# A change to a kernel

A Trainium2 kernel in raw Bass. Each change is traced through the code before it is run; then its result is given, and at the end why.

## The inputs

From the reference program:

~~~python
kernel_name = 'mk_decoder_postln_d1_seqx_r4_380f62'
~~~

The reference program's inputs, by name, type and shape:

~~~text
x: float32 [4, 512, 1024]
ctx_1024: float32 [4, 64, 256]
mask_SxS2_ff0: float32 [512, 64]
L0_attn_w_q_down: float32 [1024, 384]
L0_attn_w_q_up_nope: float32 [384, 4096]
L0_attn_w_q_up_rope: float32 [384, 2048]
L0_attn_w_kv_down: float32 [1024, 128]
L0_attn_w_k_rope: float32 [1024, 64]
L0_attn_w_uk: float32 [4096, 128]
L0_attn_w_uv: float32 [4096, 128]
L0_attn_w_out: float32 [4096, 1024]
L0_ffn_w_gate: float32 [512, 1024]
L0_ffn_s_wgate: float32 [512]
L0_ffn_w_up: float32 [512, 1024]
L0_ffn_s_wup: float32 [512]
L0_ffn_w_down: float32 [1024, 512]
L0_ffn_s_wdown: float32 [1024]
L0_ffn_inv_gate: float32 [1024]
L0_ffn_inv_up: float32 [1024]
L0_ffn_inv_inter: float32 [512]
~~~

## The kernel

This version passes the check below. Parts that the changes do not touch are left out, as marked.

~~~python
from contextlib import ExitStack
import concourse.bass as bass
from concourse import mybir
F32 = mybir.dt.float32
F32R = mybir.dt.float32r
BF16 = mybir.dt.bfloat16
ALU = mybir.AluOpType
ACT = mybir.ActivationFunctionType
AX = mybir.AxisListType.X
P = 128
BATCHES, SEQ, DM = 4, 512, 1024
ROWS = BATCHES * SEQ
HEADS, QL, KVL, DN, DR = 32, 384, 128, 128, 64
KQ = QL // P
KX = DM // P
# ... lines 16 to 28 left out
NB = ROWS // P
XHEADS, GROUPS, CTX, XD = 32, 8, 64, 32
REP = XHEADS // GROUPS
XCOL = REP * CTX
VCOL = 2 * XD + 2
# ... lines 34 to 60 left out
    def turn(self, pair, n, what, back=0):
# ... lines 62 to 65 left out
        before = sum(uses_of(j, bank) for j in range(-3, m))
# ... lines 67 to 71 left out
def decoder_program(nc, x, xT, wdn, wqp, wqr, wvp, rope_tab, ident_in, cmask_in, ctx_in, ctxT, mask4, wg_in, wu_in, wd_in,
                    inv_g, inv_u, inv_i, s_g, s_u, s_d, out):
    y_dram = nc.dram_tensor("y_dram", (NB, P, DM), F32, kind="Internal").ap()
    y_half = y_dram.rearrange("(a b) p d -> a p b d", a=HALVES)
    x2_dram = nc.dram_tensor("x2_dram", (NB, P, DM), F32, kind="Internal").ap()
    ctx = ExitStack()
    sem = lambda name: ctx.enter_context(nc.semaphore(name))
# ... lines 79 to 90 left out
    with ctx:
        ident = sb("ident", [P, P], F32)
# ... lines 93 to 125 left out
        ps = ctx.enter_context(nc.psum_tensor("ps", [P, 8, SEQ], F32))
# ... lines 127 to 150 left out
        with nc.Block() as block:
            @block.sync
            def _(sp):
                sp.dma_start(ident[:], ident_in).then_inc(s_const, 16)
# ... lines 155 to 159 left out
        with nc.Fori(0, HALVES) as half:
# ... lines 161 to 163 left out
            with nc.Block() as block:
# ... lines 165 to 174 left out
                def _(act):
                    act.wait_ge(s_wdn, at(16, 16))
                    nc.scalar.copy(w_dn[0][:], w_raw[:]).then_inc(w_hi, 1)
                    for b in range(HALF_B):
# ... lines 179 to 181 left out
                        nc.scalar.copy(x_s[0][:], x_raw[:]).then_inc(x_hi, 1)
                        for m in range(OUTS):
                            act.wait_ge(proj_done, at(OUTS * HALF_B, OUTS * b + m + 1))
                            if m < KQ:
                                nc.scalar.activation(cq[0][:, b, m, :], ps[:, m, :], ACT.Copy, scale=SCALE).then_inc(proj_hi, 1)
                            elif m == KQ:
                                nc.scalar.copy(kvT[0][:, b, :], ps[:, m, :]).then_inc(proj_hi, 1)
                                if b:
                                    act.wait_ge(kvT_done, at(HALF_B, b))
                                nc.scalar.copy(kvf[:], ps[:, m, :]).then_inc(kvf_done, 1)
# ... lines 192 to 199 left out
                        nc.scalar.copy(kv[0][:, b, :, :], ps[:, OUTS, :].rearrange("p (j r) -> p j r", j=SB)).then_inc(kv_hi, 1)
                        act.wait_ge(kr_sum, at(HALF_B, b + 1))
                        nc.scalar.copy(kr[0][:, b, :], r_sum[:]).then_inc(kr_hi, 1)
                @block.vector
                def _(dve):
                    def lo(dst, src, hi, done):
                        nc.vector.tensor_tensor(dst, src, hi.bitcast(F32), ALU.subtract).then_inc(done, 1)
                    dve.wait_ge(w_hi, at(1, 1))
                    lo(w_dn[1][:], w_raw[:], w_dn[0][:], w_lo)
                    for b in range(HALF_B):
                        dve.wait_ge(x_hi, at(HALF_B, b + 1))
                        lo(x_s[1][:], x_raw[:], x_s[0][:], x_lo)
                        for m in range(OUTS - 1):
# ... lines 213 to 216 left out
                            else:
                                nc.vector.scalar_tensor_tensor(out=cq[1][:, b, m, :], in0=ps[:, m, :], scalar=SCALE,
                                                               in1=cq[0][:, b, m, :].bitcast(F32), op0=ALU.mult,
                                                               op1=ALU.subtract).then_inc(proj_lo, 1)
# ... lines 221 to 224 left out
                        nc.vector.tensor_tensor(r_sum[:], ps[:, OUTS - 1, :], cos[:], ALU.mult).then_inc(kr_cos, 1)
# ... lines 226 to 230 left out
                def _(pool):
                    for b in range(HALF_B):
                        pool.wait_ge(kr_turn, at(HALF_B, b + 1))
                        nc.gpsimd.tensor_tensor(r_turn[:], r_turn[:], sin[:], ALU.mult).then_inc(kr_sin, 1)
                        pool.wait_ge(kr_sin, at(HALF_B, b + 1))
                        pool.wait_ge(kr_cos, at(HALF_B, b + 1))
                        nc.gpsimd.tensor_tensor(r_sum[:], r_sum[:], r_turn[:], ALU.add).then_inc(kr_sum, 1)
# ... lines 238 to 273 left out
            with nc.Block() as block:
                @block.sync
                def _(sp):
                    def step(pair, s, n):
                        if s == 1 and n // 4 + 1 < PAIRS:
                            if n >= 0:
                                sp.wait_ge(wabs_ready, at(2 * PAIRS, 2 * pair + 2))
                                sp.wait_ge(wqr_split, at(PAIRS, pair + 1))
                            sp.dma_start(wq_raw[:], wqp[pair + 1]).then_inc(s_wq, 16)
                            sp.dma_start(wqr_raw[:], wqr[pair + 1]).then_inc(s_wqr, 16)
                        if s == 0 and n < STEPS:
                            if n >= 4:
                                sp.wait_ge(wvo_ready, at(4 * PAIRS, 4 * pair))
                            sp.dma_start(wv_raw[:], wvp[pair]).then_inc(s_wv, 16)
                    segments(sp, step)
                @block.tensor
                def _(pe):
# ... lines 291 to 295 left out
                    def step(pair, s, n):
# ... lines 297 to 345 left out
                        if 0 <= n < STEPS:
                            bank = claim(pair, n, "av")
                            for j in range(SB):
                                pe.wait_ge(pT_lo, count(pair, s, 3, 0, (1, 2, 3, 3)[j]))
                                for c, (ki, pi) in enumerate(((0, 0), (0, 1), (1, 0))):
                                    last = nc.tensor.matmul(ps[:, PB0 + bank, P * j:SEQ], kv[ki][:, b, j, :],
                                                            pT[pi][:, TCOL[j]:TCOL[j] + TLEN[j]],
                                                            start=(j == 0 and c == 0), stop=(j == SB - 1 and c == 2))
                            last.then_inc(filled[bank], 1)
                        if s in (1, 2):
# ... lines 356 to 362 left out
                            if 0 <= n < STEPS:
                                pe.wait_ge(s_wv, at(16 * PAIRS, 16 * (pair + 1)))
                                c0 = KVL + SEQ * (s - 1)
                                for hh in range(2):
                                    nc.tensor.matmul(ps[:, TB0 + 1 + hh, :], wv_raw[:, hh, 0:KVL], wv_raw[:, hh, c0:c0 + SEQ],
                                                     start=True, stop=True).then_inc(wvo_ready, 1)
                        if 2 <= n < STEPS + 2:
                            bo = (b + 1) % 2
                            for i in range(SB):
                                bank = claim(pair, n, f"wo{i}")
                                for hh in range(2):
                                    for c, (oi, wi) in enumerate(((0, 0), (0, 1), (1, 0))):
                                        last = nc.tensor.matmul(ps[:, PB0 + bank, :], outT[oi][:, bo, hh, P * i:P * i + P],
                                                                wvo[wi][:, hh, SEQ * h:SEQ * h + SEQ],
                                                                start=(hh == 0 and c == 0), stop=(hh == 1 and c == 2))
                                last.then_inc(filled[bank], 1)
                    segments(pe, step)
                @block.scalar
                def _(act):
# ... lines 382 to 385 left out
                    def step(pair, s, n):
                        h, b = s % 2, s // 2
                        if 0 <= n < STEPS:
                            for bank in range(3):
                                c, w = TSPAN[bank]
                                act.wait_ge(pT_ready, count(pair, s, 3, 0, bank + 1))
                                nc.scalar.copy(pT[0][:, c:c + w], ps[:, TB0 + bank, 0:w]).then_inc(pT_hi, 1)
                        if 0 <= n + 2 < STEPS:
                            nc.scalar.copy(qlat[0][:, h, :], full(pair, n, "q")).then_inc(q_hi, 1)
                            if h == 0:
# ... lines 396 to 398 left out
                                nc.scalar.copy(r_raw[:], src).then_inc(rot_raw, 1)
                        for k, i in enumerate(ORDER):
                            if k == 2 and 0 <= n < STEPS:
                                nc.scalar.copy(outT[0][:, b, h, :], full(pair, n, "av")).then_inc(av_hi, 1)
                            if 0 <= n + 1 < STEPS:
# ... lines 404 to 408 left out
                                nc.scalar.activation(prob[:, PCOL[i]:PCOL[i] + P * (i + 1)], ps[:, bk, c0:c0 + P * (i + 1)],
                                                     ACT.Exp, bias=nmax[:, i:i + 1],
                                                     accum_out=rsum[:, i:i + 1]).then_inc(exp_done, 1)
                        if 0 <= n + 2 < STEPS and h == 0:
                            act.wait_ge(rot_raw, at(STEPS // 2, pair * 2 + s // 2 + 2))
                            for q in range(4):
                                o = q ^ 1
                                last = nc.scalar.copy(r_turn[32 * q:32 * q + 32, :], r_raw[32 * o:32 * o + 32, :])
                            last.then_inc(rot_turn, 1)
                        if s in (1, 2):
                            if n // 4 + 1 < PAIRS:
                                act.wait_ge(wabs_ready, at(2 * PAIRS, 2 * pair + 2 + s))
                                nc.scalar.copy(wabs[0][:, s - 1, :, :], ps[:, TB0, 0:QL].rearrange(
                                    "p (k r) -> p k r", k=KQ)).then_inc(wabs_hi, 1)
                            if 0 <= n < STEPS:
                                for hh in range(2):
                                    act.wait_ge(wvo_ready, at(4 * PAIRS, 4 * pair + 2 * s - 1 + hh))
                                    nc.scalar.copy(wvo[0][:, hh, SEQ * (s - 1):SEQ * s], ps[:, TB0 + 1 + hh, :]).then_inc(wvo_hi, 1)
                        if 0 <= n + 1 < STEPS:
                            for k, i in enumerate(ORDER):
# ... lines 429 to 431 left out
                                nc.scalar.activation(prob[:, c:c + w], prob[:, c:c + w], ACT.Copy,
                                                     scale=rinv[:, i:i + 1]).then_inc(norm_done, 1)
                        if 0 <= n + 2 < STEPS and h == 0:
                            act.wait_ge(rot_sum, at(STEPS // 2, pair * 2 + s // 2 + 2))
                            for hh in range(2):
                                r = slice(64 * hh, 64 * hh + 64)
                                nc.scalar.copy(q_rope[r, hh, :], r_sum[r, :]).then_inc(rot_hi, 1)
                        if s == 1 and n // 4 + 1 < PAIRS:
# ... lines 440 to 444 left out
                            nc.scalar.copy(wqrs[0][:], wqr_raw[:]).then_inc(wqr_hi, 1)
                    segments(act, step)
                @block.vector
                def _(dve):
                    def lo(dst, src, hi, done):
                        nc.vector.tensor_tensor(dst, src, hi.bitcast(F32), ALU.subtract).then_inc(done, 1)
                    def step(pair, s, n):
                        h, b = s % 2, s // 2
                        if 0 <= n < STEPS:
                            for bank in range(3):
                                c, w = TSPAN[bank]
                                dve.wait_ge(pT_hi, count(pair, s, 3, 0, bank + 1))
                                lo(pT[1][:, c:c + w], ps[:, TB0 + bank, 0:w], pT[0][:, c:c + w], pT_lo)
                        if 0 <= n + 2 < STEPS:
                            bank, v, _ = T.turn(pair, n, "q")
                            dve.wait_ge(q_hi, count(pair, s, 1, 2, 1))
                            lo(qlat[1][:, h, :], ps[:, PB0 + bank, :], qlat[0][:, h, :], drained[bank])
                            if h == 0:
# ... lines 463 to 466 left out
                                nc.vector.tensor_tensor(r_sum[:], ps[:, PB0 + bank, :], cos[:], ALU.mult).then_inc(drained[bank], 1)
                        if 0 <= n + 1 < STEPS:
                            for k, i in enumerate(ORDER):
# ... lines 470 to 473 left out
                                nc.vector.tensor_tensor(diag, diag, cmask[:], ALU.add).then_inc(masked, 1)
# ... lines 475 to 477 left out
                                nc.vector.tensor_reduce(nmax[:, i:i + 1], ps[:, bk, c0:c0 + w], AX, ALU.max,
                                                        negate=True).then_inc(neg_max, 1)
                        if 0 <= n < STEPS:
                            bank, v, _ = T.turn(pair, n, "av")
                            dve.wait_ge(av_hi, count(pair, s, 1, 0, 1))
                            lo(outT[1][:, b, h, :], ps[:, PB0 + bank, :], outT[0][:, b, h, :], drained[bank])
# ... lines 484 to 488 left out
                        def add_out(i):
# ... lines 490 to 494 left out
                            dst = y[:, SB * bo + i, SEQ * h:SEQ * h + SEQ]
                            nc.vector.tensor_tensor(dst, ps[:, PB0 + bank, :], dst, ALU.add).then_inc(drained[bank], 1)
# ... lines 497 to 499 left out
                        for i in range(SB):
                            if has_out:
                                add_out(i)
                            if i == 0 and prep_q:
                                dve.wait_ge(wabs_hi, at(2 * PAIRS, pair * 2 + 2 + s))
                                lo(wabs[1][:, s - 1, :, :], ps[:, TB0, 0:QL].rearrange("p (k r) -> p k r", k=KQ),
                                   wabs[0][:, s - 1, :, :], wabs_lo)
                            if i in (1, 2) and prep_o:
                                hh = i - 1
                                cs = slice(SEQ * (s - 1), SEQ * s)
                                dve.wait_ge(wvo_hi, at(4 * PAIRS, pair * 4 + 2 * (s - 1) + hh + 1))
                                lo(wvo[1][:, hh, cs], ps[:, TB0 + 1 + hh, :], wvo[0][:, hh, cs], wvo_lo)
                        if 0 <= n + 2 < STEPS and h == 0:
                            dve.wait_ge(rot_hi, at(STEPS, (pair * 2 + s // 2 + 1) * 2 + 2))
                            for hh in range(2):
                                r, o = slice(64 * hh, 64 * hh + 64), slice(64 - 64 * hh, 128 - 64 * hh)
                                lo(q_rope[o, hh, :], r_sum[r, :], q_rope[r, hh, :], rot_lo)
                    segments(dve, step)
                @block.gpsimd
                def _(pool):
                    def step(pair, s, n):
                        h, b = s % 2, s // 2
                        if 0 <= n + 2 < STEPS and h == 0:
                            pool.wait_ge(rot_turn, at(STEPS // 2, pair * 2 + s // 2 + 2))
                            nc.gpsimd.tensor_tensor(r_turn[:], r_turn[:], sin[:], ALU.mult).then_inc(rot_sin, 1)
                            pool.wait_ge(rot_sin, at(STEPS // 2, pair * 2 + s // 2 + 2))
                            bank, v, _ = T.turn(pair, n, "rope")
                            pool.wait_ge(drained[bank], v)
                            nc.gpsimd.tensor_tensor(r_sum[:], r_sum[:], r_turn[:], ALU.add).then_inc(rot_sum, 1)
                        if s == 1 and n // 4 + 1 < PAIRS:
                            pool.wait_ge(wqr_hi, at(PAIRS, pair + 2))
                            nc.gpsimd.tensor_tensor(wqrs[1][:], wqr_raw[:], wqrs[0][:].bitcast(F32),
                                                    ALU.subtract).then_inc(wqr_split, 1)
                    segments(pool, step)
# ... lines 534 to 542 left out
        kb = [sb(f"kb{i}", [P, BATCHES, GROUPS, XCOL], F32R) for i in range(2)]
        vb = [sb(f"vb{i}", [P, BATCHES, GROUPS, VCOL], F32R) for i in range(2)]
        stage_c = place["at"]
        kb_raw = sb("kb_raw", [P, BATCHES, GROUPS, XCOL], F32)
        vb_raw = sb("vb_raw", [P, BATCHES, GROUPS, VCOL], F32)
        place["at"] = stage_c
        yin = sb("yin", [P, 2, DM], F32)
        mk = sb("mk", [P, 2, CTX], F32)
        x1 = sb("x1", [P, 4, DM], F32)
        x1T = [sb(f"x1T{i}", [P, KX, P], F32R) for i in range(2)]
        lg = sb("lg", [P, 2, XHEADS * CTX], F32)
        xpT = [sb(f"xpT{i}", [P, XHEADS // 2, P], F32R) for i in range(2)]
        av = sb("av", [P, DM], F32)
        x2o = sb("x2o", [P, 2, DM], F32)
        mx = sb("mx", [P, 2, XHEADS], F32)
        rs = sb("rs", [P, XHEADS], F32)
        halfneg, carry = sb("halfneg", [P, 1], F32), sb("carry", [P, 1], F32)
        st1, st2 = sb("st1", [P, 2, 6], F32), sb("st2", [P, 2, 6], F32)
        mv1, mv2 = sb("mv1", [P, 2], F32), sb("mv2", [P, 2], F32)
        ve1, ve2 = sb("ve1", [P, 1], F32), sb("ve2", [P, 1], F32)
        rstd1, rstd2 = sb("rstd1", [P, 1], F32), sb("rstd2", [P, 1], F32)
        kv_zero, kv_raw, kbv_hi, kbv_lo, vb_zero = (sem(s) for s in ("kv_zero", "kv_raw", "kbv_hi", "kbv_lo", "vb_zero"))
        with nc.Block() as block:
            @block.vector
            def _(dve):
# ... lines 568 to 573 left out
                nc.vector.tensor_tensor(kb[1][:], kb_raw[:], kb[0][:].bitcast(F32), ALU.subtract).then_inc(kbv_lo, 1)
                dve.wait_ge(kbv_hi, 2)
                nc.vector.tensor_tensor(vb[1][:], vb_raw[:], vb[0][:].bitcast(F32), ALU.subtract).then_inc(kbv_lo, 1)
                nc.vector.memset(halfneg[:], -0.5).then_inc(kbv_lo, 1)
            @block.sync
            def _(sp):
                sp.wait_ge(kv_zero, 3)
                for b in range(BATCHES):
                    for r in range(REP):
                        sp.dma_start(kb_raw[XD * r:XD * r + XD, b, :, CTX * r:CTX * r + CTX],
                                     ctxT[b].rearrange("(g d) t -> d g t", d=XD)).then_inc(kv_raw, 16)
                    for k in range(2):
                        sp.dma_start(vb_raw[CTX * k:CTX * k + CTX, b, :, XD * k:XD * k + XD],
                                     ctx_in[b].rearrange("t (g d) -> t g d", d=XD)).then_inc(kv_raw, 16)
            @block.scalar
            def _(act):
                act.wait_ge(kv_raw, 16 * BATCHES * (REP + 2))
                nc.scalar.copy(kb[0][:], kb_raw[:]).then_inc(kbv_hi, 1)
                nc.scalar.copy(vb[0][:], vb_raw[:]).then_inc(kbv_hi, 1)
        y_ld = [sem("y_ld0"), sem("y_ld1")]
        a_stat, a_mean, a_var, a_rstd, a_x1 = (sem(s) for s in ("a_stat", "a_mean", "a_var", "a_rstd", "a_x1"))
        x1T_done, x1T_hi, x1T_lo = sem("x1T_done"), sem("x1T_hi"), sem("x1T_lo")
        xs_done, xs_out, xmask, xmax, xsub, xexp = (sem(s) for s in ("xs_done", "xs_out", "xmask", "xmax", "xsub", "xexp"))
        xpT_done, xpT_hi, xpT_lo = sem("xpT_done"), sem("xpT_hi"), sem("xpT_lo")
# ... lines 598 to 604 stand in the diff
                step(0, s, s)
# ... lines 606 to 710 stand in the diff
                def lo(dst, src, hi, done):
                    nc.vector.tensor_tensor(dst, src, hi.bitcast(F32), ALU.subtract).then_inc(done, 1)
                def stats(src, st, mv, ve, s_stat, s_mean, s_var, n):
                    for k in range(2):
                        last = nc.vector.bn_stats(st[:, k, :], src[:, SEQ * k:SEQ * k + SEQ])
                    last.then_inc(s_stat, 1)
                    dve.wait_ge(s_stat, n + 1)
                    nc.vector.tensor_scalar(carry[:], halfneg[:], 1.0, None, ALU.mult)
                    nc.vector.bn_aggr(mv[:], st[:].rearrange("p a b -> p (a b)")).then_inc(s_mean, 1)
                    dve.wait_ge(s_mean, n + 1)
# ... lines 721 to 759 stand in the diff
                            dve.wait_ge(xav_done, n * 3 + v + 1)
# ... lines 761 to 774 stand in the diff
                                rs[:, 2 * at0:2 * at0 + 2 * w].rearrange("p (k h) -> p k h", h=2).unsqueeze(3).broadcast_to(
# ... lines 776 to 807 stand in the diff
        wd = [sb(f"wd{i}", [P, KF, DM], F32R) for i in range(2)]
        stage_f = place["at"]
        w3_raw = [sb(f"w3_raw{i}", [P, KX * FF], F32) for i in range(3)]
        place["at"] = stage_f
        bc_g, bc_u = sb("bc_g", [P, DM], F32), sb("bc_u", [P, DM], F32)
        bc_i, bc_sg, bc_su = (sb(n, [P, FF], F32) for n in ("bc_i", "bc_sg", "bc_su"))
        bc_sd = sb("bc_sd", [P, DM], F32)
        x2 = sb("x2", [P, 4, DM], F32)
        xb = sb("xb", [P, DM], BF16)
        qg, qu = sb("qg", [P, DM], F32), sb("qu", [P, DM], F32)
        qgT, quT = sb("qgT", [P, KX, P], F32R), sb("quT", [P, KX, P], F32R)
        gate, up, eg = (sb(n, [P, FF], F32) for n in ("gate", "up", "eg"))
        ib = sb("ib", [P, FF], BF16)
        qi = sb("qi", [P, FF], F32)
        qiT = sb("qiT", [P, KF, P], F32R)
        o = sb("o", [P, DM], F32)
        fo = sb("fo", [P, 2, DM], F32)
        amax_g, amax_u, amax_i = (sb(n, [P, 1], F32) for n in ("amax_g", "amax_u", "amax_i"))
        sc_g, sc_u = sb("sc_g", [P, 2], F32), sb("sc_u", [P, 2], F32)
        sc_i = sb("sc_i", [P, 2], F32)
        rg, ru, ri = (sb(n, [P, 1], F32) for n in ("rg", "ru", "ri"))
        halfneg2, carry2 = sb("halfneg2", [P, 1], F32), sb("carry2", [P, 1], F32)
        st3, mv3, ve3, rstd3 = sb("st3", [P, 2, 6], F32), sb("mv3", [P, 2], F32), sb("ve3", [P, 1], F32), sb("rstd3", [P, 1], F32)
        w3_ld, w3_hi, w3_lo, bc_ld = sem("w3_ld"), sem("w3_hi"), sem("w3_lo"), sem("bc_ld")
        with nc.Block() as block:
            @block.sync
            def _(sp):
                for i, w in enumerate((wg_in, wu_in, wd_in)):
# ... lines 836 to 841 left out
            def _(act):
                act.wait_ge(w3_ld, 48)
                for i, w in enumerate((wg, wu, wd)):
                    nc.scalar.copy(w[0][:].rearrange("p a b -> p (a b)"), w3_raw[i][:]).then_inc(w3_hi, 1)
            @block.vector
            def _(dve):
                for i, w in enumerate((wg, wu, wd)):
                    dve.wait_ge(w3_hi, i + 1)
                    nc.vector.tensor_tensor(w[1][:].rearrange("p a b -> p (a b)"), w3_raw[i][:],
                                            w[0][:].rearrange("p a b -> p (a b)").bitcast(F32), ALU.subtract).then_inc(w3_lo, 1)
# ... lines 852 to 862 left out
        with nc.Block() as block:
            @block.sync
            def _(sp):
                def fetch(t, s, ts):
                    if ts >= 4:
                        sp.wait_ge(f_res, t - 3)
                    sp.dma_start(x2[:, s, :], x2_dram[t]).then_inc(x2_ld[s], 16)
                def step(r, s, ts):
                    t = 4 * r + s
                    if live(ts, 0):
                        fetch(t, s, ts)
                    if live(ts, 3):
                        sp.wait_ge(l_out, t - 2)
                        sp.dma_start(out[t - 3], fo[:, (s + 1) % 2, :]).then_inc(out_st[(s + 1) % 2], 16)
                iterations(sp, step, 3)
                sp.wait_ge(out_st[0], 8 * NB)
                sp.wait_ge(out_st[1], 8 * NB)
            @block.tensor
            def _(pe):
                def turn(dst_bank, src, done, width):
                    for k in range(width // P):
                        last = nc.tensor.transpose(ps[:, dst_bank + k // 4, P * (k % 4):P * (k % 4) + P], src[:, P * k:P * k + P], ident[:])
                        if k % 4 == 3:
                            last.then_inc(done, 1)
                def product(bank, xT_, w, chunks, c0):
                    for k in range(chunks):
                        for i in range(2):
                            last = nc.tensor.matmul(ps[:, bank, :], xT_[:, k, :], w[i][:, k, c0:c0 + SEQ],
                                                    start=(k == 0 and i == 0), stop=(k == chunks - 1 and i == 1))
                    return last
                def step(r, s, ts):
                    t = 4 * r + s
                    if live(ts, 1):
                        n = t - 1
                        pe.wait_ge(f_qg, n + 1)
                        turn(0, qg, f_tg, DM)
                        pe.wait_ge(f_qu, n + 1)
                        turn(2, qu, f_tu, DM)
                    if live(ts, 2):
                        pe.wait_ge(f_qi, t - 1)
                        turn(5, qi, f_ti, FF)
                    if live(ts, 1):
                        n = t - 1
                        pe.wait_ge(f_eg, 2 * n + 2)
                        if ts > 1:
                            pe.wait_ge(f_g, n)
                        product(4, qgT, wg, KX, 0).then_inc(f_gate, 1)
                        pe.wait_ge(f_eu, 2 * n + 2)
                        if ts > 1:
                            pe.wait_ge(f_ei, n)
                        product(5, quT, wu, KX, 0).then_inc(f_up, 1)
                    if live(ts, 2):
                        n = t - 2
                        pe.wait_ge(f_ei, n + 1)
                        if ts > 2:
                            pe.wait_ge(f_o, n)
                        product(6, qiT, wd, KF, 0)
                        product(7, qiT, wd, KF, SEQ).then_inc(f_down, 1)
                iterations(pe, step, 2)
            @block.scalar
            def _(act):
                def step(r, s, ts):
                    t = 4 * r + s
                    if live(ts, 1):
                        n = t - 1
                        for k in range(2):
                            act.wait_ge(f_tg, 2 * n + k + 1)
                            nc.scalar.activation(qgT[:, 4 * k:4 * k + 4, :], ps[:, k, :].rearrange("p (a b) -> p a b", a=4),
                                                 ACT.Copy, bias=-MAGIC).then_inc(f_eg, 1)
                    if live(ts, 0):
                        act.wait_ge(x2_ld[s], (t - s) * 4 + 16)
                        if ts > 0:
                            act.wait_ge(f_xu, t)
                        nc.scalar.copy(xb[:], x2[:, s, :]).then_inc(f_xb, 1)
                    if live(ts, 2):
                        n = t - 2
                        act.wait_ge(f_ti, n + 1)
                        nc.scalar.activation(qiT[:], ps[:, 5, :].rearrange("p (a b) -> p a b", a=4), ACT.Copy,
                                             bias=-MAGIC).then_inc(f_ei, 1)
                    if live(ts, 1):
                        n = t - 1
                        act.wait_ge(f_g, n + 1)
                        if ts > 1:
                            act.wait_ge(f_sil, n)
                        nc.scalar.activation(eg[:], gate[:], ACT.Exp, scale=-1.0).then_inc(f_exp, 1)
                iterations(act, step, 2)
            @block.vector
            def _(dve):
                def quantise(src, amax, sc, rec, s_amax, s_sc, s_rec, s_q, n):
                    nc.vector.tensor_reduce(amax[:], src[:], AX, ALU.max, apply_absolute_value=True).then_inc(s_amax, 1)
                    dve.wait_ge(s_amax, n + 1)
                    nc.vector.tensor_scalar(sc, amax[:], 1.0 / QMAX, 1e-8, ALU.mult, ALU.max).then_inc(s_sc, 1)
# ... lines 955 to 957 left out
                    nc.vector.tensor_scalar(src[:], src[:], rec[:], MAGIC, ALU.mult, ALU.add).then_inc(s_q, 1)
                def step(r, s, ts):
                    t = 4 * r + s
                    if live(ts, 1):
                        n = t - 1
                        for k in range(2):
                            dve.wait_ge(f_tu, 2 * n + k + 1)
                            nc.vector.tensor_scalar(quT[:, 4 * k:4 * k + 4, :], ps[:, 2 + k, :].rearrange("p (a b) -> p a b", a=4),
                                                    MAGIC, None, ALU.subtract).then_inc(f_eu, 1)
# ... lines 967 to 969 left out
                    if live(ts, 1):
                        dve.wait_ge(f_gate, t)
                        nc.vector.scalar_tensor_tensor(out=gate[:], in0=ps[:, 4, :], scalar=sc_g[:, (s + 1) % 2:(s + 1) % 2 + 1],
                                                       in1=bc_sg[:], op0=ALU.mult, op1=ALU.mult).then_inc(f_g, 1)
# ... lines 974 to 976 left out
                    if live(ts, 1):
                        n = t - 1
                        dve.wait_ge(f_exp, t)
                        nc.vector.tensor_scalar(eg[:], eg[:], 1.0, None, ALU.add).then_inc(f_1, 1)
# ... lines 981 to 983 left out
                        nc.vector.scalar_tensor_tensor(out=up[:], in0=ps[:, 5, :], scalar=sc_u[:, (s + 1) % 2:(s + 1) % 2 + 1],
                                                       in1=bc_su[:], op0=ALU.mult, op1=ALU.mult).then_inc(f_u, 1)
                        dve.wait_ge(f_r, t)
                        nc.vector.tensor_tensor(eg[:], gate[:], eg[:], ALU.mult).then_inc(f_sil, 1)
                        dve.wait_ge(f_sil, t)
                        dve.wait_ge(f_u, t)
                        nc.vector.tensor_tensor(up[:], eg[:], up[:], ALU.mult).then_inc(f_int, 1)
# ... lines 991 to 997 left out
                    if live(ts, 2):
# ... lines 999 to 1002 left out
                        for k in range(2):
                            cs = slice(SEQ * k, SEQ * k + SEQ)
                            last = nc.vector.scalar_tensor_tensor(out=o[:, cs], in0=ps[:, 6 + k, :],
                                                                  scalar=sc_i[:, s % 2:s % 2 + 1], in1=bc_sd[:, cs],
                                                                  op0=ALU.mult, op1=ALU.mult)
                        last.then_inc(f_o, 1)
                    if live(ts, 2):
                        n = t - 2
                        dve.wait_ge(f_res, n + 1)
                        for k in range(2):
                            last = nc.vector.bn_stats(st3[:, k, :], o[:, SEQ * k:SEQ * k + SEQ])
                        last.then_inc(l_stat, 1)
                        dve.wait_ge(l_stat, n + 1)
                        nc.vector.tensor_scalar(carry2[:], rg[:], 1.0, None, ALU.mult)
                        nc.vector.bn_aggr(mv3[:], st3[:].rearrange("p a b -> p (a b)")).then_inc(l_mean, 1)
                        dve.wait_ge(l_mean, n + 1)
                        nc.vector.tensor_scalar(ve3[:], mv3[:, 1:2], EPS, None, ALU.add).then_inc(l_var, 1)
# ... lines 1020 to 1022 left out
                        nc.vector.tensor_scalar(fo[:, s % 2, :], o[:], mv3[:, 0:1], rstd3[:], ALU.subtract,
                                                ALU.mult).then_inc(l_out, 1)
                iterations(dve, step, 2)
            @block.gpsimd
            def _(pool):
                nc.gpsimd.memset(halfneg2[:], -0.5).then_inc(f_small, 1)
                pool.wait_ge(f_small, 1)
                def step(r, s, ts):
                    t = 4 * r + s
                    if live(ts, 0):
                        if ts > 0:
                            pool.wait_ge(f_tg, 2 * t)
                        pool.wait_ge(f_xb, t + 1)
                        nc.gpsimd.tensor_tensor(qg[:], xb[:], bc_g[:], ALU.mult).then_inc(f_xg, 1)
                        if ts > 0:
                            pool.wait_ge(f_tu, 2 * t)
                        nc.gpsimd.tensor_tensor(qu[:], xb[:], bc_u[:], ALU.mult).then_inc(f_xu, 1)
                    if live(ts, 1):
                        n = t - 1
                        pool.wait_ge(f_ib, n + 1)
                        if ts > 1:
                            pool.wait_ge(f_ti, n)
                        nc.gpsimd.tensor_tensor(qi[:], ib[:], bc_i[:], ALU.mult).then_inc(f_xi, 1)
                    if live(ts, 2):
                        n = t - 2
                        pool.wait_ge(f_o, n + 1)
                        nc.gpsimd.tensor_tensor(o[:], o[:], x2[:, (s + 2) % 4, :], ALU.add).then_inc(f_res, 1)
                        pool.wait_ge(l_var, n + 1)
                        nc.gpsimd.tensor_tensor(rstd3[:], ve3[:], halfneg2[:], ALU.pow).then_inc(l_rstd, 1)
                iterations(pool, step, 2)
def kernel(**inputs):
# ... lines 1054 to 1084 left out
    lay["mask4"] = c(np.tile(g["mask_SxS2_ff0"], (BATCHES, 1)).reshape(NB, P, CTX))
# ... lines 1086 to 1097 left out
~~~

## The check

Each version is built for the chip and then run in the instruction-level simulator with its race detector on. The run must end, and the outputs must be finite and agree with the reference within bounds. A version can fail by a data race, a semaphore race, a deadlock, NaN or inf, wrong values, a read of memory that it has not written, or a refusal by the build. The simulator fills memory that was never written with NaN and refuses most reads of bytes that still belong to an earlier tile. The race detector takes semaphore waits and drains, with what follows from them, as order. Queue order serves between TensorE's matmuls and transposes, except in the row-tile case below; on another engine it does not order a compute instruction's write after an earlier compute instruction's read, whatever the distance. It also counts as data races, when nothing orders them, two engines on one PSUM bank and 32-partition quadrant, reads included; two matmuls from different row tiles of one tiling mode into one bank and quadrant; and two Pool instructions in which different Q7 cores both read or both write the same 16 partitions, the cores being counted from each operand's start partition. A wait on an engine's compute instruction covers its earlier compute instructions. Most reads of SBUF or PSUM bytes last written under another tensor's name are refused, padding included.

## Change 1, to the kernel above

~~~diff
--- before.py
+++ after.py
@@ -598,7 +598,7 @@
         xav_done, xav_inv, xav_out, xres = sem("xav_done"), sem("xav_inv"), sem("xav_out"), sem("xres")
         d_stat, d_mean, d_var, d_rstd, d_x2 = (sem(s) for s in ("d_stat", "d_mean", "d_var", "d_rstd", "d_x2"))
         x2_st = [sem("x2_st0"), sem("x2_st1")]
-        BX, BS, BT, BV = 0, 1, 3, 5
+        BS, BT, BV = 0, 2, 5
         VP = (7, 7, 2)
         def iterations(eng, step, extra):
             for s in range(4):
@@ -606,105 +606,102 @@
             with eng.Fori(1, NB // 4) as r:
                 for s in range(4):
                     step(r, s, 4 + s)
-            for s in range(extra):
-                step(NB // 4, s, NB + s)
+            for k in range(extra):
+                step(NB // 4 + k // 4, k % 4, NB + k)
         def live(t, lag):
             return 0 <= t - lag < NB
         with nc.Block() as block:
             @block.sync
             def _(sp):
-                def load(t, s, ts):
-                    if ts >= 2:
-                        sp.wait_ge(a_x1, t - 1)
-                        sp.wait_ge(xmask, t - 1)
-                    sp.dma_start(yin[:, s % 2, :], y_dram[t]).then_inc(y_ld[s % 2], 16)
-                    sp.dma_start(mk[:, s % 2, :], mask4[t]).then_inc(y_ld[s % 2], 16)
                 def step(r, s, ts):
                     t = 4 * r + s
                     if live(ts, 0):
-                        load(t, s, ts)
-                    if live(ts, 4):
-                        sp.wait_ge(d_x2, t - 3)
-                        sp.dma_start(x2_dram[t - 4], x2o[:, s % 2, :]).then_inc(x2_st[s % 2], 16)
-                iterations(sp, step, 4)
+                        if ts >= 2:
+                            sp.wait_ge(a_x1, t - 1)
+                            sp.wait_ge(xmask, t - 1)
+                        sp.dma_start(yin[:, s % 2, :], y_dram[t]).then_inc(y_ld[s % 2], 16)
+                        sp.dma_start(mk[:, s % 2, :], mask4[t]).then_inc(y_ld[s % 2], 16)
+                    if live(ts, 6):
+                        sp.wait_ge(d_x2, t - 5)
+                        sp.dma_start(x2_dram[t - 6], x2o[:, s % 2, :]).then_inc(x2_st[s % 2], 16)
+                iterations(sp, step, 6)
                 sp.wait_ge(x2_st[0], 8 * NB)
                 sp.wait_ge(x2_st[1], 8 * NB)
             @block.tensor
             def _(pe):
                 def step(r, s, ts):
                     t = 4 * r + s
-                    if live(ts, 2):
-                        n, p = t - 2, s % 2
+                    if live(ts, 3):
+                        n, p = t - 3, (s + 1) % 2
                         for q in range(4):
                             if q == 0:
                                 pe.wait_ge(xexp, n + 1)
-                            if q >= 2 or ts > 2:
-                                pe.wait_ge(xpT_lo, n * 4 + q - 1)
+                            if q == 3:
+                                pe.wait_ge(xpT_lo, n * 4 + 1)
                             for k in range(4):
                                 c = (4 * q + k) * P
-                                last = nc.tensor.transpose(ps[:, BT + q % 2, P * k:P * k + P], lg[:, p, c:c + P], ident[:])
+                                last = nc.tensor.transpose(ps[:, BT + q % 3, P * k:P * k + P], lg[:, p, c:c + P], ident[:])
                             last.then_inc(xpT_done, 1)
-                    if live(ts, 0):
-                        pe.wait_ge(a_x1, t + 1)
+                    if live(ts, 1):
+                        n = t - 1
+                        pe.wait_ge(a_x1, n + 1)
+                        if ts > 1:
+                            pe.wait_ge(xs_out, n * 4)
                         for q in range(2):
-                            if q or ts > 0:
-                                pe.wait_ge(x1T_lo, t * 2 + q)
                             for k in range(4):
                                 c = (4 * q + k) * P
-                                last = nc.tensor.transpose(ps[:, BX, P * k:P * k + P], x1[:, s, c:c + P], ident[:])
+                                last = nc.tensor.transpose(ps[:, BS + q, P * k:P * k + P], x1[:, (s + 3) % 4, c:c + P], ident[:])
                             last.then_inc(x1T_done, 1)
-                    if live(ts, 2):
-                        n = t - 2
-                        batch = r + (s - 2) // 4
+                    if live(ts, 3):
+                        n, batch = t - 3, r + (s - 3) // 4
                         pair = 0
                         for v in range(3):
-                            if v == 0 and ts > 2:
+                            if v == 0 and ts > 3:
                                 pe.wait_ge(xav_out, n)
                             for k in range(VP[v]):
                                 if pair % 4 == 0:
                                     pe.wait_ge(xpT_lo, n * 4 + pair // 4 + 1)
-                                for c, (pi, vi) in enumerate(((0, 0), (1, 0), (0, 1))):
+                                for c, (pi, vi) in enumerate(((0, 0), (0, 1), (1, 0))):
                                     last = nc.tensor.matmul(ps[:, BV + v, VCOL * k:VCOL * k + VCOL], xpT[pi][:, pair, :],
-                                                            vb[vi][:, batch, pair // 2, :],
-                                                            start=(c == 0), stop=(c == 2))
+                                                            vb[vi][:, batch, pair // 2, :], start=(c == 0), stop=(c == 2))
                                 pair += 1
                             last.then_inc(xav_done, 1)
-                    if live(ts, 0):
+                    if live(ts, 1):
+                        n, batch = t - 1, r + (s - 1) // 4
                         for q in range(4):
-                            if q >= 2 or ts > 0:
-                                pe.wait_ge(xs_out, t * 4 + q - 1)
-                            if q % 2 == 0:
-                                pe.wait_ge(x1T_lo, t * 2 + q // 2 + 1)
+                            if q >= 2:
+                                pe.wait_ge(xs_out, n * 4 + q - 1)
+                            if q == 0:
+                                pe.wait_ge(x1T_lo, n * 2 + 2)
                             for k in range(2):
                                 g = 2 * q + k
                                 for c, (xi, ki) in enumerate(((0, 0), (0, 1), (1, 0))):
                                     last = nc.tensor.matmul(ps[:, BS + q % 2, XCOL * k:XCOL * k + XCOL], x1T[xi][:, g, :],
-                                                            kb[ki][:, r, g, :], start=(c == 0), stop=(c == 2))
+                                                            kb[ki][:, batch, g, :], start=(c == 0), stop=(c == 2))
                             last.then_inc(xs_done, 1)
                 iterations(pe, step, 3)
             @block.scalar
             def _(act):
                 def step(r, s, ts):
                     t = 4 * r + s
-                    if live(ts, 2):
-                        n = t - 2
+                    if live(ts, 3):
+                        n = t - 3
                         for q in range(4):
                             act.wait_ge(xpT_done, n * 4 + q + 1)
-                            nc.scalar.copy(xpT[0][:, 4 * q:4 * q + 4, :], ps[:, BT + q % 2, :].rearrange(
+                            nc.scalar.copy(xpT[0][:, 4 * q:4 * q + 4, :], ps[:, BT + q % 3, :].rearrange(
                                 "p (k s) -> p k s", k=4)).then_inc(xpT_hi, 1)
-                    if live(ts, 0):
+                    if live(ts, 1):
                         for q in range(2):
-                            act.wait_ge(x1T_done, t * 2 + q + 1)
-                            nc.scalar.copy(x1T[0][:, 4 * q:4 * q + 4, :], ps[:, BX, :].rearrange(
+                            act.wait_ge(x1T_done, (t - 1) * 2 + q + 1)
+                            nc.scalar.copy(x1T[0][:, 4 * q:4 * q + 4, :], ps[:, BS + q, :].rearrange(
                                 "p (k s) -> p k s", k=4)).then_inc(x1T_hi, 1)
-                    if live(ts, 1):
-                        act.wait_ge(xsub, t)
-                        nc.scalar.activation(lg[:, (s + 1) % 2, :], lg[:, (s + 1) % 2, :], ACT.Exp).then_inc(xexp, 1)
-                    if live(ts, 0):
                         for q in range(4):
-                            act.wait_ge(xs_done, t * 4 + q + 1)
-                            nc.scalar.activation(lg[:, s % 2, SEQ * q:SEQ * q + SEQ], ps[:, BS + q % 2, :], ACT.Copy,
+                            act.wait_ge(xs_done, (t - 1) * 4 + q + 1)
+                            nc.scalar.activation(lg[:, (s + 1) % 2, SEQ * q:SEQ * q + SEQ], ps[:, BS + q % 2, :], ACT.Copy,
                                                  scale=1.0 / XD ** 0.5).then_inc(xs_out, 1)
+                    if live(ts, 2):
+                        act.wait_ge(xsub, t - 1)
+                        nc.scalar.activation(lg[:, s % 2, :], lg[:, s % 2, :], ACT.Exp).then_inc(xexp, 1)
                 iterations(act, step, 3)
             @block.vector
             def _(dve):
@@ -721,39 +718,45 @@
                     nc.vector.tensor_scalar(ve[:], mv[:, 1:2], EPS, None, ALU.add).then_inc(s_var, 1)
                 def step(r, s, ts):
                     t = 4 * r + s
+                    if live(ts, 3):
+                        for q in range(4):
+                            dve.wait_ge(xpT_hi, (t - 3) * 4 + q + 1)
+                            sl = slice(4 * q, 4 * q + 4)
+                            lo(xpT[1][:, sl, :], ps[:, BT + q % 3, :].rearrange("p (k s) -> p k s", k=4), xpT[0][:, sl, :], xpT_lo)
+                    if live(ts, 5):
+                        dve.wait_ge(d_rstd, t - 4)
+                        if ts >= 7:
+                            dve.wait_ge(x2_st[(s + 1) % 2], (t - 5 - (s + 1) % 2) * 8)
+                        nc.vector.tensor_scalar(x2o[:, (s + 1) % 2, :], x1[:, (s + 3) % 4, :], mv2[:, 0:1], rstd2[:],
+                                                ALU.subtract, ALU.mult).then_inc(d_x2, 1)
+                    if live(ts, 1):
+                        n = t - 1
+                        dve.wait_ge(a_rstd, n + 1)
+                        if ts >= 5:
+                            dve.wait_ge(d_x2, t - 4)
+                        nc.vector.tensor_scalar(x1[:, (s + 3) % 4, :], yin[:, (s + 1) % 2, :], mv1[:, 0:1], rstd1[:],
+                                                ALU.subtract, ALU.mult).then_inc(a_x1, 1)
+                    if live(ts, 2):
+                        dve.wait_ge(xmask, t - 1)
+                        nc.vector.tensor_reduce(mx[:, s % 2, :], lg[:, s % 2, :].rearrange("p (h t) -> p h t", t=CTX), AX,
+                                                ALU.max).then_inc(xmax, 1)
+                    if live(ts, 1):
+                        for q in range(2):
+                            dve.wait_ge(x1T_hi, (t - 1) * 2 + q + 1)
+                            sl = slice(4 * q, 4 * q + 4)
+                            lo(x1T[1][:, sl, :], ps[:, BS + q, :].rearrange("p (k s) -> p k s", k=4), x1T[0][:, sl, :], x1T_lo)
+                    if live(ts, 4):
+                        dve.wait_ge(xres, t - 3)
+                        if ts >= 5:
+                            dve.wait_ge(d_x2, t - 4)
+                        stats(x1[:, s % 4, :], st2, mv2, ve2, d_stat, d_mean, d_var, t - 4)
                     if live(ts, 0):
                         dve.wait_ge(y_ld[s % 2], (t - s % 2) * 16 + 32)
+                        if ts >= 1:
+                            dve.wait_ge(a_x1, t)
                         stats(yin[:, s % 2, :], st1, mv1, ve1, a_stat, a_mean, a_var, t)
                     if live(ts, 3):
-                        dve.wait_ge(xres, t - 2)
-                        stats(x1[:, (s + 1) % 4, :], st2, mv2, ve2, d_stat, d_mean, d_var, t - 3)
-                    if live(ts, 1):
-                        n, p = t - 1, (s + 1) % 2
-                        dve.wait_ge(xmask, t)
-                        nc.vector.tensor_reduce(mx[:, p, :], lg[:, p, :].rearrange("p (h t) -> p h t", t=CTX), AX,
-                                                ALU.max).then_inc(xmax, 1)
-                    if live(ts, 0):
-                        dve.wait_ge(a_rstd, t + 1)
-                        nc.vector.tensor_scalar(x1[:, s, :], yin[:, s % 2, :], mv1[:, 0:1], rstd1[:], ALU.subtract,
-                                                ALU.mult).then_inc(a_x1, 1)
-                    if live(ts, 2):
-                        for q in range(4):
-                            dve.wait_ge(xpT_hi, (t - 2) * 4 + q + 1)
-                            sl = slice(4 * q, 4 * q + 4)
-                            lo(xpT[1][:, sl, :], ps[:, BT + q % 2, :].rearrange("p (k s) -> p k s", k=4), xpT[0][:, sl, :], xpT_lo)
-                    if live(ts, 0):
-                        for q in range(2):
-                            dve.wait_ge(x1T_hi, t * 2 + q + 1)
-                            sl = slice(4 * q, 4 * q + 4)
-                            lo(x1T[1][:, sl, :], ps[:, BX, :].rearrange("p (k s) -> p k s", k=4), x1T[0][:, sl, :], x1T_lo)
-                    if live(ts, 3):
-                        dve.wait_ge(d_rstd, t - 2)
-                        if ts >= 5:
-                            dve.wait_ge(x2_st[(s + 1) % 2], (t - 3 - (s + 1) % 2) * 8)
-                        nc.vector.tensor_scalar(x2o[:, (s + 1) % 2, :], x1[:, (s + 1) % 4, :], mv2[:, 0:1], rstd2[:],
-                                                ALU.subtract, ALU.mult).then_inc(d_x2, 1)
-                    if live(ts, 2):
-                        n = t - 2
+                        n = t - 3
                         at0 = 0
                         for v in range(3):
                             w = VP[v]
@@ -761,14 +764,9 @@
                             o = ps[:, BV + v, 0:VCOL * w].rearrange("p (k c) -> p k c", c=VCOL)
                             nc.vector.reciprocal(rs[:, 2 * at0:2 * at0 + 2 * w].rearrange("p (k c) -> p k c", c=2),
                                                  o[:, :, 2 * XD:VCOL]).then_inc(xav_inv, 1)
-                            at0 += w
-                        dve.wait_ge(xav_inv, n * 3 + 3)
-                        if ts > 2:
-                            dve.wait_ge(xres, n)
-                        at0 = 0
-                        for v in range(3):
-                            w = VP[v]
-                            o = ps[:, BV + v, 0:VCOL * w].rearrange("p (k c) -> p k c", c=VCOL)
+                            dve.wait_ge(xav_inv, n * 3 + v + 1)
+                            if v == 0 and ts > 3:
+                                dve.wait_ge(xres, n)
                             last = nc.vector.tensor_tensor(
                                 av[:, 2 * XD * at0:2 * XD * (at0 + w)].rearrange("p (k h d) -> p k h d", h=2, d=XD),
                                 o[:, :, 0:2 * XD].rearrange("p k (h d) -> p k h d", d=XD),
@@ -776,32 +774,33 @@
                                     [P, w, 2, XD]), ALU.mult)
                             at0 += w
                         last.then_inc(xav_out, 1)
-                iterations(dve, step, 3)
+                iterations(dve, step, 5)
             @block.gpsimd
             def _(pool):
                 def step(r, s, ts):
                     t = 4 * r + s
-                    if live(ts, 0):
-                        pool.wait_ge(a_var, t + 1)
+                    if live(ts, 1):
+                        pool.wait_ge(a_var, t)
                         nc.gpsimd.tensor_tensor(rstd1[:], ve1[:], halfneg[:], ALU.pow).then_inc(a_rstd, 1)
-                    if live(ts, 3):
-                        pool.wait_ge(d_var, t - 2)
+                    if live(ts, 5):
+                        pool.wait_ge(d_var, t - 4)
                         nc.gpsimd.tensor_tensor(rstd2[:], ve2[:], halfneg[:], ALU.pow).then_inc(d_rstd, 1)
-                    if live(ts, 1):
-                        p = (s + 1) % 2
+                    if live(ts, 2):
+                        n, p = t - 2, s % 2
                         l3 = lg[:, p, :].rearrange("p (h t) -> p h t", t=CTX)
-                        pool.wait_ge(xmax, t)
+                        pool.wait_ge(xs_out, n * 4 + 4)
+                        nc.gpsimd.tensor_tensor(l3, l3, mk[:, p, :].unsqueeze(1).broadcast_to([P, XHEADS, CTX]),
+                                                ALU.add).then_inc(xmask, 1)
+                    if live(ts, 4):
+                        pool.wait_ge(xav_out, t - 3)
+                        nc.gpsimd.tensor_tensor(x1[:, s % 4, :], x1[:, s % 4, :], av[:], ALU.add).then_inc(xres, 1)
+                    if live(ts, 2):
+                        n, p = t - 2, s % 2
+                        l3 = lg[:, p, :].rearrange("p (h t) -> p h t", t=CTX)
+                        pool.wait_ge(xmax, n + 1)
                         nc.gpsimd.tensor_tensor(l3, l3, mx[:, p, :].unsqueeze(2).broadcast_to([P, XHEADS, CTX]),
                                                 ALU.subtract).then_inc(xsub, 1)
-                    if live(ts, 2):
-                        pool.wait_ge(xav_out, t - 1)
-                        nc.gpsimd.tensor_tensor(x1[:, (s + 2) % 4, :], x1[:, (s + 2) % 4, :], av[:], ALU.add).then_inc(xres, 1)
-                    if live(ts, 0):
-                        l3 = lg[:, s % 2, :].rearrange("p (h t) -> p h t", t=CTX)
-                        pool.wait_ge(xs_out, t * 4 + 4)
-                        nc.gpsimd.tensor_tensor(l3, l3, mk[:, s % 2, :].unsqueeze(1).broadcast_to([P, XHEADS, CTX]),
-                                                ALU.add).then_inc(xmask, 1)
-                iterations(pool, step, 3)
+                iterations(pool, step, 5)
         place["at"] = tail_base
         wg = [sb(f"wg{i}", [P, KX, FF], F32R) for i in range(2)]
         wu = [sb(f"wu{i}", [P, KX, FF], F32R) for i in range(2)]
~~~

### Trace

1. Hunks in order.
 - Banks: `BX` goes. `BS, BT, BV = 0, 2, 5`, so scores and x1 transposes use banks 0-1, probability transposes 2-4, attention output 5-7.
 - `iterations`: only the tail changes, to `step(NB // 4 + k // 4, k % 4, NB + k)`. The peeled head and the `Fori` body stay.
 - sync: load at lag 0, `x2_dram` store at lag 6 (was 4), extra 6.
 - tensor: probability transposes and attention output at lag 3, x1 transposes and scores at lag 1; waits altered.
 - scalar: the same lags, exp at lag 2.
 - vector: reordered; stats 1 lag 0, x1 lag 1, max lag 2, normalise lag 3, stats 2 lag 4, x2o lag 5; new waits on `a_x1` and `d_x2`; extra 5.
 - gpsimd: rstd1 lag 1, mask and subtract lag 2, residual lag 4, rstd2 lag 5; extra 5.

2. Banks. Can the x1 transposes into banks 0 and 1 overwrite scores still being read? `pe.wait_ge(xs_out, n * 4)` needs all four score copies of tile n-1. Scores then wait for `x1T_lo` at `n * 2 + 2`, which follows both engines' reads of both banks. For q of 2 and 3, `xs_out` at `n * 4 + q - 1` frees banks 0 and 1. These close.

3. Banks 2-4: q 0, 1, 2 use banks 2, 3, 4, and q 3 uses bank 2 again. `if q == 3: pe.wait_ge(xpT_lo, n * 4 + 1)` frees bank 2. For q 0 to 2 of the next tile there is no wait on the spot, but the previous tile's matmuls waited at pair 12 for `n * 4 + 4`, so all four reads are done. Banks 5-7 wait `xav_out >= n`. Closed.

4. Slots. x1 of tile t-1 lies at `(s + 3) % 4`, tile t-4 at `s % 4`, and tile t-5 at `(s + 3) % 4`. Tile t-1 replaces tile t-5, whose x2o precedes it in the same step, with `d_x2 >= t - 4` between. lg of tile t-1 replaces tile t-3: the scalar copy waits `xs_done`, which PE posts after its transposes of tile t-3. Both indexings are right, provided every step really runs its lag-5 part.

5. Loads. At t = 2 the load of `yin` slot 0 waits `a_x1 >= 1` and `xmask >= 1`, the last readers of tile 0. The mask's own read of `mk` has no direct `y_ld` wait, but `xs_out` follows PE, which follows `a_x1`, which follows the vector wait on `y_ld`. Closed.

6. First trips for liveness. Vector step t waits xpT of tile t-3, then d_rstd, a_rstd, xmask, x1T_hi, xres and xav_done. Pool step t runs rstd1, rstd2, mask, residual, subtract. Mask of tile t-2 needs only scores made at step t-1. Residual of tile t-4 needs `xav_out` from vector step t-1. Subtract needs vector's max, which needs mask, already earlier on Pool. No cycle at steps 0 to 7.

7. The schedule's flags. Printed code: the head runs `step(0, s, s)`, then `with eng.Fori(1, NB // 4) as r:` runs `step(r, s, 4 + s)`. NB = 2048 / 128 = 16, so r is 1, 2, 3, while `ts` is only 4, 5, 6, 7 in every trip. `live` returns `0 <= t - lag < NB` on `ts`. Is the largest lag covered by the smallest `ts` of 4? Formerly the largest was 4, and `live(4, 4)` is true. Now `live(4, 5)` is -1, false; `live(4, 6)` and `live(5, 6)` are false too. One body serves all r, so these are false at t = 4, 8 and 12 (and 5, 9, 13 for lag 6). At t = 4 and 5 that is right; at t = 8 tile 3 should take its lag-5 part and does not.

8. Trip r = 1: t = 4 skips lag 5. At t = 5, 6, 7 Pool waits `d_var` for 1, 2, 3 and posts `d_rstd` 1, 2, 3. Vector waits `d_rstd` 1, 2, 3 and posts `d_x2` 1, 2, 3 for tiles 0, 1, 2. The store at t = 6 and 7 waits `d_x2` 1 and 2. All are met.

9. Trip r = 2, t = 8, ts = 4. Pool skips rstd2 and vector skips x2o for tile 3, so `d_rstd` and `d_x2` stay 3. The guards `if ts >= 5: dve.wait_ge(d_x2, t - 4)` are also off at ts = 4, so vector writes tile 7 into x1 slot 3 and stats of tile 4 into mv2. Is that an unordered access first? Slot 3 was last touched by Pool's residual at t = 7, which vector awaited through `xres`, and by bn_stats, covered by the `d_stat` wait. mv2 was last read by x2o of tile 2, covered by `d_x2 >= 3` at t = 7, and by the ve2 instruction, covered by vector's later `a_stat` wait on itself. So these are lost data but not races. `d_var` reaches 5 (tiles 0 to 4).

10. t = 9, ts = 5. `live(5, 5)` is true. Pool: `a_var >= 9` is met by stats of tile 8 at t = 8; `d_var >= t - 4 = 5` is met; rstd2 is written and `d_rstd` becomes 4. Vector: `dve.wait_ge(d_rstd, t - 4)` asks for 5 and has 4. Can another increment arrive? The next `d_rstd` increment stands in Pool's step t = 10.

11. Can Pool reach t = 10? In step 9 its mask of tile 7 needs `xs_out >= 32`, coming from t = 8 work: met. Residual of tile 5 needs `xav_out >= 6`, posted at vector's t = 8: met. Then `pool.wait_ge(xmax, n + 1)` with n = 7 asks for 8. Vector's max of tile 7 is in its step 9, after the blocked `d_rstd` wait; `xmax` is 7. Pool therefore waits for vector and vector waits for Pool. No other engine increments `d_rstd` or `xmax`.

12. Remaining places. The epilogue indices are right: k = 4 gives `step(5, 0, 20)`, t = 20. The final `x2_st` waits ask for 128 each and would also lack stores skipped at t = 8, 9, 12 and 13, but that comes later. Normalise writes `av` after `xres >= n`; `rs` reuse is covered by the earlier `xres` wait. No earlier fault is found.

13. Ranking. The certain fault is the lag of 5 and 6 under a peel of only four steps. Values lost at t = 8 never reach a comparison, since at t = 9 vector holds at `d_rstd >= 5` with 4 posted and Pool holds at `xmax >= 8` with 7. This happens on every schedule, so the forecast is a hang.

Verdict before the run: it deadlocks (chance of passing: 3 in 100).

### Result

The version deadlocked.

~~~text
DeadlockException: Deadlock detected!
simulate(): machine quiescent with 8 timeline(s) still parked — deadlock:
  Core 0: DVE waits for PL, PL waits for DVE.
  The program has branches, so an instruction said to be still to come may never run.
  Core 0: DVE is stuck at I-6170 (TensorScalarPtr, kernel.py:730): d_rstd (Sem185) is 4 and must be >= 5. PL I-6559 (TensorTensor, kernel.py:787) adds 1 on each pass of its loop, and PL is stuck in that loop at I-6569; 7 more instructions would add to it.
  Core 0: PL is stuck at I-6569 (TensorTensor, kernel.py:801): xmax (Sem172) is 7 and must be >= 8. DVE I-6094 (TensorReduce, kernel.py:741) adds 1 on each pass of its loop, and DVE is stuck in that loop at I-6170; 5 more instructions would add to it.
  Core 0: PE is stuck at I-4970 (RegisterAlu, just before kernel.py:653): a_x1 (Sem165) is 8 and must be >= 9. DVE I-6090 (TensorScalarPtr, kernel.py:737) adds 1 on each pass of its loop, and DVE is stuck in that loop at I-6170; 4 more instructions would add to it.
  Core 0: SP is stuck at I-4430 (EventSemaphore, just before kernel.py:622): a_x1 (Sem165) is 8 and must be >= 9. DVE I-6090 (TensorScalarPtr, kernel.py:737) adds 1 on each pass of its loop, and DVE is stuck in that loop at I-6170; 4 more instructions would add to it.
  Core 0: ACT is stuck at I-5836 (TensorCopy, kernel.py:696): x1T_done (Sem166) is 16 and must be >= 17. PE I-4715 (Matmult, kernel.py:653) adds 1 on each pass of its loop, an
~~~

## Trying a fix

Steps 7 to 11 already found it: the lag-5 parts of `step` are skipped at t = 8, so `d_rstd` stays at 4 where DVE needs 5, and PL needs `xmax` 8 with 7 posted. The repair must make every `ts` in the `Fori` body at least 6.

~~~diff
--- before.py
+++ after.py
@@ -602,9 +602,9 @@
         VP = (7, 7, 2)
         def iterations(eng, step, extra):
-            for s in range(4):
-                step(0, s, s)
-            with eng.Fori(1, NB // 4) as r:
+            for k in range(8):
+                step(k // 4, k % 4, k)
+            with eng.Fori(2, NB // 4) as r:
                 for s in range(4):
-                    step(r, s, 4 + s)
+                    step(r, s, 8 + s)
             for k in range(extra):
                 step(NB // 4 + k // 4, k % 4, NB + k)
~~~

The head covers t = 0 to 7 and the loop t = 8 to 15 with `ts` 8 to 11, so lags 5 and 6 are live in every trip and each `x2_st` reaches 128. The same `iterations` serves the last stage, whose printed thresholds stop at 4. The risks are a slot or semaphore fault in steady state that the hang hid, a left-out test on `ts`, and the longer unrolled code. Recounting the printed waits shows none, so a pass is likely. Chance of passing: 90 in 100.

The patched version passed the check.

With `ts` of 8 to 11 in the loop every lag up to 6 is live on every trip, and the check found no further fault in the patched version; it was not run on a chip. A smallest `ts` of 6 would make every lag live but would still drop the `x2_st` wait under `if ts >= 7` in the step with `ts` 6; a smallest `ts` of 8 keeps that wait too. The patch cures the fault and keeps every overlap of the change. It gives up one loop trip for four more unrolled steps, also in the last stage, which shares `iterations` and did not need them.

## Why change 1 failed

The rule comes from the code: a loop body is emitted once, so the Python test `live(ts, lag)` is settled for all its trips by the `ts` passed in, and the smallest must be no less than the largest lag. Before the change the largest lag was 4 and so was the smallest `ts`, which fitted exactly. The two waits form a real cycle by the emitted instructions, so a chip would hang too (not run).

The trace in hindsight. The forecast before the run was right, and by the real cause. Step 7 decided it, and steps 9 to 11 gave the counts that the message printed.

Step 4 left open whether every step runs its lag-5 part; step 7 and the result answer no. Step 9 named the `ts >= 5` waits that are off at `ts` 4. The `x2_st` wait under `if ts >= 7` was likewise off at `ts` 5 and 6, where x2o is written, but the hang came first in the loop's second trip. The missing stores named in step 12 have the same cause: sync skips lag 6 at t = 8, 9, 12 and 13, and the patched version restores them. The bank closings of steps 2 and 3 agree with the pass of the patched version, whose bank lines are the same; this settles nothing about a chip.

To carry over. When a software pipeline is deepened around a loop whose body is emitted once, check that the smallest guard value passed in the body is at least the largest lag; otherwise, in the body's steps whose guard is below that lag, the stage is dropped on every trip while waits elsewhere count on it. Check also each other threshold on the guard value: where a test such as `ts >= 7` holds back a wait, the steps of the body below it lose that wait on every trip, which is safe only if something else gives the order.
